# A change to a kernel

A Trainium2 kernel in raw Bass. Each change is traced through the code before it is run; then its result is given, and at the end why.

## The inputs

From the reference program:

~~~python
kernel_name = 'mk_conv_attn_hybrid_d4_conv_nhwc128_d0c0c3'
~~~

The reference program's inputs, by name, type and shape:

~~~text
x: float32 [4, 64, 64, 128]
L0_conv_w_in: float32 [128, 512]
L0_conv_conv_w: float32 [3, 3, 1, 256]
L0_conv_conv_b: float32 [256]
L0_conv_w_xproj: float32 [256, 40]
L0_conv_w_dt: float32 [8, 256]
L0_conv_b_dt: float32 [256]
L0_conv_A_log: float32 [256, 16]
L0_conv_D_param: float32 [256]
L0_conv_ln_w: float32 [256]
L0_conv_ln_b: float32 [256]
L0_conv_w_out: float32 [256, 128]
L1_conv_W_in: float32 [512, 128]
L1_conv_conv_w: float32 [256, 1, 3, 3]
L1_conv_conv_b: float32 [256]
L1_conv_x_proj_w: float32 [4, 40, 256]
L1_conv_dt_proj_w: float32 [4, 256, 8]
L1_conv_dt_proj_b: float32 [4, 256]
L1_conv_A_logs: float32 [1024, 16]
L1_conv_Ds: float32 [1024]
L1_conv_ln_w: float32 [256]
L1_conv_ln_b: float32 [256]
L1_conv_W_out: float32 [128, 256]
L2_attn_W1: float32 [256, 16]
L2_attn_b1: float32 [16]
L2_attn_w2: float32 [16, 1]
L2_attn_b2: float32 [1]
L2_ffn_gate_w: float32 [64, 128]
L2_ffn_gate_b: float32 [64]
L2_ffn_weight1: float32 [64, 129, 512]
L2_ffn_weight2: float32 [64, 513, 128]
L3_attn_Wq: float32 [128, 128]
L3_attn_bq: float32 [128]
L3_attn_Wk: float32 [128, 128]
L3_attn_bk: float32 [128]
L3_attn_Wv: float32 [128, 128]
L3_attn_bv: float32 [128]
L3_ffn_gate_w: float32 [64, 128]
L3_ffn_gate_b: float32 [64]
L3_ffn_weight1: float32 [64, 129, 512]
L3_ffn_weight2: float32 [64, 513, 128]
~~~

## The kernel

This version passes the check below. Parts that the changes do not touch are left out, as marked.

~~~python
import math
from contextlib import ExitStack
import concourse.bass as bass
from concourse import mybir
ALU = mybir.AluOpType
ACT = mybir.ActivationFunctionType
F32 = mybir.dt.float32
BF16 = mybir.dt.bfloat16
P = 128
L = 4096
W = 64
DI = 256
NS = 16
R = 8
T = 512
NCH = L // T
# ... lines 17 to 25 stand in the diff
NQ = NS // 2
NGR = DI // HP
# ... lines 28 to 33 left out
Y0, B0, M0 = 0, 2, 6
def program(nc, t, res, cdram, out, batches):
    ctx = ExitStack()
    def sb(name, shape, dt=F32):
        return ctx.enter_context(nc.sbuf_tensor(name, shape, dt))
    with ctx:
        ps = ctx.enter_context(nc.psum_tensor("ps", [P, 8, T], F32))
        counting = []
        def sem(name, credit=True):
            s = ctx.enter_context(nc.semaphore(name))
            if credit:
                counting.append(s)
            return s
        ds = bass.ds
        ident = sb("ident", [P, P])
        pair = sb("pair", [P, HP])
        anti = sb("anti", [P, HP])
# ... lines 51 to 54 left out
        eps = sb("eps", [P, 2])
        lay = []
        for n, kk in ((0, 1), (1, K)):
# ... lines 58 to 64 stand in the diff
        xT = sb("xT", [P, L])
        V = sb("V", [P, 2, L])
        ypad = sb("ypad", [P, 2, PW * PW])
# ... lines 68 to 75 stand in the diff
            starts[name] = total
            total += words
        def region(name, words, skipped=0):
            return arena[:, starts[name] + skipped:starts[name] + skipped + words]
        def whole(name):
            return region(name, sizes[name])
        D = whole("D").rearrange("p (n j t) -> p n j t", n=NS, j=4)
        wide = whole("wide").rearrange("p (a g t) -> p a g t", a=2, g=NGR)
        square = whole("Cs").rearrange("p (a h t) -> p a h t", a=2, h=2)
# ... lines 85 to 92 stand in the diff
        cr = whole("cr")
        BTs = whole("BTs").rearrange("p (a x) -> p a x", a=2)
        carry = whole("carry").rearrange("p (k x) -> p k x", k=K)
        f_bias = region("du", L // I8)
# ... lines 97 to 103 stand in the diff
        w1f, w1g = sb("w1f", [P, P]), sb("w1g", [P, P])
        b1c, w2c, b2c = sb("b1c", [P, 1]), sb("w2c", [P, 1]), sb("b2c", [P, 1])
        own = sb("own", [P, I8])
        w2pick = sb("w2pick", [P, 4, 32])
        before = sb("before", [P, T + 3 * P], BF16)
# ... lines 109 to 111 left out
        tanh = [region("D", PASS, i * PASS) for i in range(8)]
        scores = whole("duT")
        scoresT = region("G", 4 * T)
# ... lines 115 to 118 left out
        def in_g(*shape):
# ... lines 120 to 122 left out
            return v if len(shape) == 1 else v.rearrange("p (a b) -> p a b", a=shape[0])
        moe = [dict(gw=in_g(E64), gb=in_g(1), b1=in_g(4, E64), b2=in_g(P)) for _ in range(2)]
# ... lines 125 to 128 left out
        s_w = sem("weights_loaded", False)
        s_const = sem("constants_made", False)
        s_aexp = sem("decay_rates_made", False)
        bar = sem("stage_ended", False)
# ... lines 133 to 138 stand in the diff
            scan_sems.append(s)
            return s
        xp_done, cr_done = scan_sem("xproj_done"), scan_sem("c_b_ranks_copied")
        bt_ps, bt_done, c_sent = scan_sem("b_turned_psum"), scan_sem("b_turned"), scan_sem("c_in_dram")
        dt_done, ar_done = scan_sem("dt_done"), scan_sem("abs_relu_done")
# ... lines 144 to 149 left out
        g_done, ysum_done, evac = scan_sem("g_done"), scan_sem("ysum_done"), scan_sem("y_kept")
        carried = scan_sem("carry_saved")
        c_ready = [scan_sem(f"c_loaded{x}") for x in range(NCS)]
# ... lines 153 to 158 left out
        k_mu, k_yc, k_sq, k_var, k_rs = sem("mu_done"), sem("centred"), sem("squared"), sem("var_done"), sem("rstd")
        k_yn, k_yl, k_yg, k_op, k_res = sem("normed"), sem("affine"), sem("gated"), sem("out_proj"), sem("residual")
        l_mu, l_c, l_sq, l_var, l_rs, l_n = (sem("ln_mean"), sem("ln_centred"), sem("ln_squared"), sem("ln_var"),
# ... lines 162 to 185 left out
        def settled(e):
            e.sem_inc(waits_taken, 1)
# ... lines 188 to 192 left out
        def turned(v):
            return v[:, :, ::-1] if len(v.shape) == 3 else v[:, ::-1]
        def image(k, c):
            if k % 2 == 0:
                a = c * T if k == 0 else (NCH - 1) * T - c * T
                return Y[:, :, a:a + T].rearrange("p s (a b) -> p s a b", a=ROWS)
            a = c * ROWS if k == 1 else W - ROWS - c * ROWS
            return Y.rearrange("p s (h w) -> p s w h", w=W)[:, :, a:a + ROWS, :]
        def order(ly, k, c, h):
            if k % 2 == 0:
                return V[:, h, c * T:c * T + T]
            if ly == 0:
                return V[:, h, :].rearrange("p (h w) -> p w h", w=W)[:, c * ROWS:c * ROWS + ROWS, :]
            return V[:, h, :].rearrange("p (a g h w) -> p g a w h", a=4, g=4, h=16)[:, c // 2, 2 * (c % 2):2 * (c % 2) + 2]
# ... lines 207 to 217 left out
        def plan(ly):
            return [Step(ly, it) for it in range(ITS)]
        def coming(its, st, ahead):
            nx = its[st.it + ahead] if st.it + ahead < ITS else None
            return nx if nx and nx.opens else None
        def built(ly, its, st, n):
            if n >= 2:
                nx = its[st.it + 1] if st.it + 1 < ITS else None
                return (nx, n - 2) if nx and nx.opens else None
            return (st, n + NS - 2) if st.it and st.opens else None
        def by_pool(ly, p, n):
            return n % 2 == 1 if p == 0 else ly == 1 and n in (0, 1, 9, 13, 14, 15)
# ... lines 230 to 237 stand in the diff
            x = B0 + 2 * (i % 2)
            return ps[:, x:x + 2, :].rearrange("p a t -> p (a t)").rearrange("p (t u) -> p u t", u=2)
        class Pe:
            def __init__(s, e):
                s.e = e
            def xproj(s, ly, st, used):
                e, w = s.e, lay[ly]
                if used:
                    e.wait_ge(dut_done, used)
# ... lines 247 to 270 stand in the diff
                e.wait_ge(delta_done, prepped)
                for j in range(4):
                    for h in range(2):
                        m = e.transpose(ps[:, M0 + j // 2, (j % 2) * 2 * P + h * P:(j % 2) * 2 * P + h * P + P],
                                        du[:, h, j * P:j * P + P], ident[:, :])
                m.then_inc(dut_ps, 1)
            def inputs(s, ly, st, n):
# ... lines 278 to 288 left out
                for j in range(4):
                    for u in range(2):
                        g = 2 * h + u
                        for r in range(2):
                            at = 2 * HP * 2 * (1 - r) + HP * (3 - j) if st.turn_b else 2 * HP * 2 * r + HP * j
                            for x in range(2):
# ... lines 295 to 306 stand in the diff
                    for h in range(2):
                        y = ps[:, Y0 + h, :]
                        v = order(1, k, c, h)
                        if len(v.shape) == 4:
                            y = y.rearrange("p (a b c) -> p a b c", a=2, b=16)
                        e.matmul(y, skip[:, k, h, :], v, start=False, stop=False)
            def ysum(s, ly, st, n):
                e, i = s.e, st.it * NS + n
# ... lines 315 to 325 stand in the diff
                                 start=(q == 0), stop=(q == NQ - 1))
                m.then_inc(ysum_done, 1)
            def run(s, ly):
# ... lines 329 to 332 left out
                s.turn_du(its[0], 1)
                s.inputs(ly, its[0], 0)
# ... lines 335 to 340 stand in the diff
                    for n in range(NS):
                        if n + 1 < NS:
# ... lines 343 to 362 stand in the diff
            def copy_rows(s, st):
                e, p = s.e, st.p
# ... lines 365 to 371 stand in the diff
                e.activation(BTs[:, p % 2, :], ps[:, M0, 0:4 * NS], ACT.Copy).then_inc(bt_done, 1)
            def diagonal(s, ly, st, n):
# ... lines 374 to 377 left out
                for x in range(4):
                    i = e.activation(D[:, n, x, :], anti[:, :] if st.turn_b else pair[:, :], ACT.Copy,
                                     scale=BTs[:, p % 2, NS * x + n:NS * x + n + 1])
                i.then_inc(d_act, 1)
# ... lines 382 to 394 stand in the diff
                e.activation(tmp[:, :, :], tmp[:, :, :], ACT.Exp, scale=-1.0).then_inc(ex_done, 1)
            def log(s, st):
# ... lines 397 to 399 left out
                e.activation(ps[:, M0:M0 + 2, :], tmp[:, :, :], ACT.Ln, bias=1.0)
            def square(s, st, turned_du):
# ... lines 402 to 404 left out
                e.activation(du[:, :, :], tmp[:, :, :], ACT.Square, scale=math.sqrt(0.5)).then_inc(lnsq_done, 1)
            def copy_du(s, st):
                e, it = s.e, st.it
                e.wait_ge(dut_ps, it + 1)
                if it >= 2:
# ... lines 410 to 421 stand in the diff
                    return
                e.wait_ge(scan_done, 2 * i + 2)
                x = 2 * (i % NHS)
                e.activation(carry[:, st.k, 2 * n:2 * n + 2], H[:, x:x + 2, T - 1], ACT.Copy).then_inc(carried, 1)
            def decays(s, ly, st, n):
# ... lines 427 to 430 left out
                for u in range(2):
                    j = it * TILES + 2 * n + u
                    if j >= NA:
                        e.wait_ge(scan_done, j - NA + 1)
                    g = 2 * h + u
                    d = wide[:, st.p % 2, g, :]
                    e.activation(decay[:, j % NA, :], turned(d) if st.turn_b else d, ACT.Exp,
                                 scale=w["na"][:, st.kw, g, q:q + 1]).then_inc(a_ready, 1)
            def run(s, ly):
# ... lines 440 to 457 left out
                for st in its:
                    nx = its[st.it + 1] if st.it + 1 < ITS else None
                    prep, late = coming(its, st, 2), coming(its, st, 1)
                    for n in range(NS):
                        if n + 2 < NS:
                            s.decays(ly, st, n + 2)
                        elif nx:
# ... lines 465 to 467 left out
                        elif ly == 0 and st.it:
                            s.keep_state(its[st.it - 1], NS - 1)
# ... lines 470 to 483 stand in the diff
                            s.copy_rows(prep)
                        if prep and n == 15:
                            s.abs_relu(ly, prep, 0)
# ... lines 487 to 494 stand in the diff
            def softplus_max(s, st):
                e, p = s.e, st.p
                e.wait_ge(w_done, p + 1)
                e.tensor_tensor(ps[:, M0:M0 + 2, :], ps[:, M0:M0 + 2, :], du[:, :, :], ALU.max).then_inc(mx_done, 1)
            def softplus_add(s, st):
                e, p = s.e, st.p
                e.wait_ge(mx_done, p + 1)
                e.tensor_tensor(delta[:, p % 2], ps[:, M0:M0 + 2, :], delta[:, p % 2], ALU.add).then_inc(delta_done, 1)
            def scan(s, ly, st, n, h):
# ... lines 504 to 508 left out
                if h == 0 and i >= NHS:
                    e.wait_ge(g_done, i - NHS + 1)
                    if s.saved(i - NHS):
                        e.wait_ge(carried, s.saved(i - NHS))
                first = zero[:, :]
                if st.c:
                    first = carry[:, st.k if ly == 0 else 0, 2 * n + h:2 * n + h + 1]
                e.tensor_tensor_scan(H[:, 2 * (i % NHS) + h, :], decay[:, j % NA, :], b_pair(i)[:, h, :], first,
                                     ALU.mult, ALU.add).then_inc(scan_done, 1)
# ... lines 518 to 520 left out
            def keep_state(s, ly, st, n):
                e, i = s.e, st.it * NS + n
                if st.last or ly == 0:
                    return
                e.wait_ge(scan_done, 2 * i + 2)
# ... lines 526 to 538 stand in the diff
                        e.wait_ge(evac, st.it)
                    e.tensor_tensor(m, m, y, ALU.add).then_inc(evac, 1)
            def run(s, ly):
# ... lines 542 to 544 left out
                for st in its:
                    prep = coming(its, st, 1)
                    for n in range(NS):
                        s.scan(ly, st, n, 0)
                        if n:
# ... lines 550 to 564 stand in the diff
            def small(s, st):
                e, p = s.e, st.p
                e.wait_ge(lnsq_done, p + 1)
                e.tensor_tensor(du[:, :, :], tmp[:, :, :], du[:, :, :], ALU.subtract).then_inc(w_done, 1)
            def inputs(s, ly, st):
# ... lines 570 to 573 left out
                for h in range(2):
                    u = order(ly, st.k % 2, st.nat, h)
# ... lines 576 to 589 left out
            def diagonal(s, ly, st, n):
# ... lines 591 to 594 left out
                src = BTs[:, p % 2, n::NS].rearrange("p (j o) -> p j o", o=1).to_broadcast([P, 4, HP])
                mask = (anti if st.turn_b else pair)[:, :].rearrange("p (o t) -> p o t", o=1).to_broadcast([P, 4, HP])
                e.tensor_tensor(D[:, n], mask, src, ALU.mult).then_inc(d_pool, 1)
            def weigh(s, st, n):
                e, i = s.e, st.it * NS + n
                g = i // 2
                if n % 2 == 0:
                    e.wait_ge(c_ready[g % NCS], 32 * (g // NCS + 1))
                e.wait_ge(scan_done, 2 * i + 2)
                if i >= NGS:
                    e.wait_ge(ysum_done, i - NGS + 1)
                c = Cs[:, g % NCS:g % NCS + 1, :]
                c = turned(c) if st.turn_b else c
                e.tensor_tensor(G[:, 2 * (i % NGS):2 * (i % NGS) + 2, :], H[:, 2 * (i % NHS):2 * (i % NHS) + 2, :],
                                c.to_broadcast([P, 2, T]), ALU.mult).then_inc(g_done, 1)
# ... lines 610 to 629 left out
        class Sync:
            def __init__(s, e):
                s.e = e
            def send_c(s, ly, st):
                e, p = s.e, st.p
                e.wait_ge(cr_done, p + 1)
                if p >= 3:
# ... lines 637 to 643 stand in the diff
                    e.wait_ge(c_sent, 32 * (st.p + 1))
                if g >= NCS:
                    e.wait_ge(g_done, 2 * (g - NCS) + 2)
                x = g % NCS
                for u in range(2):
                    e.dma_start(Cs[HP * u:HP * u + HP, x, :], cdram[st.p % 3][2 * q + u:2 * q + u + 1, :].partition_broadcast(HP)).then_inc(c_ready[x], 16)
            def spread(s, ly, st):
                e, p = s.e, st.p
                e.wait_ge(delta_done, p + 1)
                if p >= 2:
                    e.wait_ge(scan_done, TILES * (st.it - (K if ly == 0 else 1)))
                for x in range(2):
                    for u in range(2):
                        e.dma_start(wide[HP * x:HP * x + HP, p % 2, u::2, :], delta[HP * u:HP * u + HP, p % 2, :, :]).then_inc(rep_done, 16)
# ... lines 658 to 677 left out
        def dve_front(e, ly, q):
# ... lines 679 to 706 left out
            for p in range(CP):
# ... lines 708 to 711 left out
                dst = acc[:, p % 2, :].rearrange("p (a b) -> p a b", a=16)
                for tap in range(9):
                    src = padv[:, 1, 16 * p + tap // 3:16 * p + tap // 3 + 16, tap % 3:tap % 3 + W]
# ... lines 715 to 756 left out
        def act_front(e, ly, q):
            w = lay[ly]
            e.wait_ge(gn_v, of(q, 2, 4))
            e.activation(gn[:, 6:7], gn[:, 4:5], ACT.Ln, bias=eps[:, 0:1]).then_inc(gn_a, 1)
            e.wait_ge(gn_a, of(q, 0, 2))
            e.activation(gn[:, 6:7], gn[:, 6:7], ACT.Exp, scale=-0.5).then_inc(gn_a, 1)
            e.wait_ge(border, of(q, 0, 1))
            for c in range(NCH):
                for h in range(2):
                    e.wait_ge(pr_done, of(q, 2 * c + h, 2 * NCH))
                    e.activation(padv[:, h, 1 + ROWS * c:1 + ROWS * c + ROWS, 1:1 + W],
                                 ps[:, 2 + 2 * (c % 2) + h, :].rearrange("p (a b) -> p a b", a=ROWS),
                                 ACT.Copy).then_inc(pad_done, 1)
            def silu(dst_h, row, rows, src, bias):
                if ly == 0:
                    e.activation(V[:, dst_h, row * W:(row + rows) * W], src, ACT.Silu, bias=bias).then_inc(silu_done, 1)
                else:
                    hg, wh = row // 16, row % 16
                    v = V[:, dst_h, hg * 1024:hg * 1024 + 1024].rearrange("p (g a b) -> p a g b", g=4, a=16)
                    e.activation(v[:, wh:wh + rows], src.rearrange("p (a g b) -> p a g b", a=rows, g=4),
                                 ACT.Silu, bias=bias).then_inc(silu_done, 1)
            for h, c in turns:
                if h == 0:
                    e.wait_ge(cv_done, of(q, c, NCH))
                    silu(0, ROWS * c, ROWS, ps[:, 6 + c % 2, :], w["cb"][:, 0:1])
                else:
                    e.wait_ge(cvd_done, of(q, 9 * c + 8, 9 * CP))
                    silu(1, 16 * c, 16, acc[:, c % 2, :], 0.0)
        def dve_back(e, ly, q):
# ... lines 786 to 791 stand in the diff
            def centre(c):
                e.wait_ge(k_mu, of(q, c, NCH))
                if c >= 2:
                    e.wait_ge(k_yn, of(q, 2 * (c - 2) + 1, 2 * NCH))
                for h in range(2):
                    e.tensor_tensor(yc[:, c % 2, h, :], Y[:, h, c * T:c * T + T], ps[:, c % 2, :], ALU.subtract).then_inc(k_yc, 1)
            def norm(c):
                e.wait_ge(k_rs, of(q, 2 * c + 1, 2 * NCH))
# ... lines 800 to 806 stand in the diff
                e.tensor_tensor(yn[:, c % 2], yn[:, c % 2], V[:, :, c * T:c * T + T], ALU.mult).then_inc(k_yg, 1)
            def add(c):
                e.wait_ge(k_op, of(q, c, NCH))
                e.tensor_tensor(xT[:, c * T:c * T + T], xT[:, c * T:c * T + T], ps[:, 4 + c % 2, :], ALU.add).then_inc(k_res, 1)
# ... lines 811 to 819 left out
        def pe_back(e, ly, q):
# ... lines 821 to 836 left out
            def var(c):
                e.wait_ge(k_sq, of(q, c, NCH))
                if c >= 2:
                    e.wait_ge(k_rs, of(q, 2 * (c - 2), 2 * NCH))
# ... lines 841 to 857 left out
        def act_back(e, ly, q):
# ... lines 859 to 863 left out
            settled(e)
            e.preload_act_table_set("natural_log_exp_and_others")
            def squared(c):
# ... lines 867 to 869 left out
                e.activation(square[:, c % 2], delta[:, c % 2], ACT.Square).then_inc(k_sq, 1)
            def rstd(c):
# ... lines 872 to 880 stand in the diff
                    e.activation(normed[:, c % 2, h, :], normed[:, c % 2, h, :], ACT.Identity, scale=w["lw"][:, h:h + 1],
                                 bias=w["lb"][:, h:h + 1]).then_inc(k_yl, 1)
# ... lines 883 to 889 left out
        def ln_pe(e, q, src):
            def mu(c):
                if c >= 2:
                    e.wait_ge(l_c, of(q, c - 2, NCH))
                e.matmul(ps[:, c % 2, :], mean128[:, :].to_broadcast([P, P]), src(c), start=True, stop=True).then_inc(l_mu, 1)
            def var(c):
                e.wait_ge(l_sq, of(q, c, NCH))
                if c >= 2:
                    e.wait_ge(l_rs, of(q, 2 * (c - 2), 2 * NCH))
                e.matmul(ps[:, 2 + c % 2, :], mean128[:, :].to_broadcast([P, P]), tmp[:, c % 2, :], start=True, stop=True).then_inc(l_var, 1)
# ... lines 900 to 904 left out
        def ln_act(e, q, dst):
            for i in range(NCH + 1):
                if i < NCH:
# ... lines 908 to 910 left out
                    e.activation(tmp[:, i % 2, :], dst(i), ACT.Square).then_inc(l_sq, 1)
                if i >= 1:
                    c = i - 1
# ... lines 914 to 922 stand in the diff
                    e.wait_ge(l_mu, of(q, i, NCH))
                    e.tensor_tensor(dst(i), src(i), ps[:, i % 2, :], ALU.subtract).then_inc(l_c, 1)
# ... lines 925 to 931 stand in the diff
        passes = [(J, off, min(PASS, J * T - off)) for J in range(1, JB + 1) for off in range(0, J * T, PASS)]
# ... lines 933 to 935 left out
        def walk(e, b, run):
            np_, nb_ = 0, 0
            for J in range(1, JB + 1):
                mine = [x for x in passes if x[0] == J]
                settled(e)
# ... lines 941 to 968 left out
        def pe_attn(e, b):
            ln_pe(e, b, cols(xT))
            for c in range(NCH):
                e.wait_ge(l_n, of(b, c, NCH))
# ... lines 973 to 1031 left out
        def act_attn(e, b):
# ... lines 1033 to 1044 left out
            def block_(J, r, blk, mine, prev):
# ... lines 1046 to 1049 left out
                for i, (off, N, p, bank) in enumerate(mine):
                    if i:
                        prev = (J, blk, mine[i - 1])
                    for u in range(4):
                        e.wait_ge(sc_mm, val(p, 4, u) - 2)
                        for c in range(4):
                            e.activation(tanh[(4 * u + c) % NT][:, 0:N], a_g[:, off:off + N], ACT.Tanh,
                                         bias=row_bias[:, 4 * c + u:4 * c + u + 1]).then_inc(th_done, 1)
                        if prev and u == 0:
                            exp(prev)
            def exp(prev):
# ... lines 1061 to 1063 left out
                e.activation(scores[:, 0:N], ps[:, 0:N // T, :].rearrange("p a t -> p (a t)"), ACT.Exp,
                             bias=b2c[:, :]).then_inc(e_done, 1)
# ... lines 1066 to 1107 left out
        B = batches
# ... lines 1109 to 1233 left out
        class ActTail:
            def norm(s, e, q, b):
                ln_act(e, q, cols(img(b)))
            def logits(s, e, f):
                for b in range(B):
                    for c in range(NCH):
# ... lines 1240 to 1242 left out
                        e.activation(logit[a:a + E64, b // 2, c * T:c * T + T], ps[a:a + E64, c % 2, :], ACT.Identity,
                                     bias=moe[f]["gb"][a:a + E64, :]).then_inc(lg_rdy, 1)
# ... lines 1245 to 1284 left out
            def attend(s, e, b):
# ... lines 1286 to 1290 left out
                for c in range(NCH):
# ... lines 1292 to 1294 left out
                    e.activation(tmp[:, c % 2, :], ps[:, c % 2, :], ACT.Identity, scale=kvs[:, NCH:NCH + 1],
                                 bias=kvs[:, NCH + 1:NCH + 2]).then_inc(q_out, 1)
# ... lines 1297 to 1380 left out
        class SyncTail(PoolTail):
            def experts(s, e, f):
                m = f + 2
                def load(g, u):
# ... lines 1385 to 1389 left out
                    e.dma_start(slots[2 * u + 1].rearrange("p (e h) -> p e h", e=EG),
                                t[f"u2_{m}"][ds(EG * g, EG), 0:HID, :].rearrange("e (p c) o -> p e (c o)", c=4)).then_inc(d_w2[u], 16)
# ... lines 1392 to 1394 left out
        def tail(e, x, load, store):
# ... lines 1396 to 1405 left out
            for f in range(2):
# ... lines 1407 to 1416 left out
                for b in range(B):
# ... lines 1418 to 1421 left out
                    if f == 0:
# ... lines 1423 to 1426 left out
                        store(res, b)
# ... lines 1428 to 1434 left out
        def _(e):
            n = 0
            for ly, w in enumerate(lay):
# ... lines 1438 to 1445 stand in the diff
            assert n == N_WEIGHTS
            with e.Fori(0, batches) as b:
                e.dma_start(xT[:], t["xT"][ds(b, 1)].rearrange("a p l -> (a p) l")).then_inc(s_x, 16)
                e.wait_ge(s_x, b * 16 + 16)
# ... lines 1450 to 1458 stand in the diff
                e.wait_ge(s_store, b * 16 + 16)
                settled(e)
                barrier(e, b * (NSTG + 2) + (NSTG + 1))
            loads = [B * 16]
            def load(what, b):
                if what == "weights":
                    for dst, name in ((wq, "wq"), (wk, "wk"), (wv, "wv"), (qkvb, "qkvb")):
                        e.dma_start(dst, t[name]).then_inc(s_w, 16)
                    for m, w in zip((2, 3), moe):
                        for name in ("gw", "gb", "b1", "b2"):
                            e.dma_start(w[name], t[f"{name}_{m}"]).then_inc(s_w, 16)
                    e.wait_ge(s_w, 16 * (N_WEIGHTS + 12))
                else:
                    e.dma_start(xT[:], res[b]).then_inc(s_x, 16)
# ... lines 1473 to 1475 left out
            def store(dst, b):
                e.dma_start(dst[b], xT[:]).then_inc(s_store, 16)
# ... lines 1478 to 1481 left out
        def _(e):
            e.memset(ident[:], 0.0).then_inc(s_const, 1)
# ... lines 1484 to 1488 left out
            e.memset(eps[:, 0:1], 1e-5).then_inc(s_const, 1)
            e.memset(eps[:, 1:2], 1e-10).then_inc(s_const, 1)
# ... lines 1491 to 1493 left out
            for s in counting:
                e.nop().then_inc(s, CR)
# ... lines 1496 to 1498 left out
            e.affine_select(out=anti[:], in_=anti[:], compare_op=ALU.not_equal, fill=1.0, base=1 - HP,
                            pattern=[[1, HP]], channel_multiplier=1).then_inc(s_const, 1)
# ... lines 1501 to 1528 left out
        def _(e):
            e.wait_ge(s_w, 16 * N_WEIGHTS)
            for ly, w in enumerate(lay):
                e.tensor_scalar(w["na"][:], w["na"][:], 85.0, None, ALU.min).then_inc(s_aexp, 1)
                kk = w["kk"]
# ... lines 1534 to 1559 left out
        def _(e):
# ... lines 1561 to 1563 left out
            for ly, w in enumerate(lay):
                e.activation(w["na"][:], w["na"][:], ACT.Exp).then_inc(s_aexp, 1)
# ... lines 1566 to 1584 left out
        def _(e):
            e.wait_ge(s_w, 16 * N_WEIGHTS)
            x = Pe(e)
            with e.Fori(0, batches) as b:
# ... lines 1589 to 1595 left out
                    barrier(e, b * (NSTG + 2) + (3 + 3 * ly))
                pe_attn(e, b)
# ... lines 1598 to 1604 stand in the diff
    from concourse import mybir as _mybir
    from concourse.bass_utils import run_bass_kernel_spmd as _run
    i = {k: np.asarray(v) for k, v in inputs.items()}
    B = i["x"].shape[0]
    def halves(a):
        return a.reshape(a.shape[0], 2, P, -1).transpose(2, 0, 1, 3)
    def pairs(a):
        return a.reshape(a.shape[0], NGR, HP, NQ, 2).transpose(4, 2, 0, 1, 3).reshape(P, a.shape[0], NGR, NQ)
    def c_b_ranks(a):
        return np.concatenate([a[..., R + NS:], a[..., R:R + NS], a[..., :R]], axis=-1)
    a = {"xT": i["x"].reshape(B, L, P).transpose(0, 2, 1)}
# ... lines 1616 to 1655 left out
    res = nc.dram_tensor("residual_dram", (B, P, L), _mybir.dt.float32, kind="Internal").ap()
# ... lines 1657 to 1660 left out
~~~

## The check

Each version is built for the chip and then run in the instruction-level simulator with its race detector on. The run must end, and the outputs must be finite and agree with the reference within bounds. A version can fail by a data race, a semaphore race, a deadlock, NaN or inf, wrong values, a read of memory that it has not written, or a refusal by the build. The simulator fills memory that was never written with NaN and refuses most reads of bytes that still belong to an earlier tile.

## Change 1, to the kernel above

~~~diff
--- before.py
+++ after.py
@@ -17,9 +17,10 @@
 TILES = 2 * NS
 K = 4
 ITS = K * NCH
-NA, NHS, NGS, NCS = 6, 3, 3, 4
+NA, NHS, NGS, NCS = 6, 4, 6, 4
 PW = W + 2
 CR = 64
+LAG = (1, 1, 1, 2, 2, 1, 1, 1, 1, 1, 2, 1, 2, 1, 2, 1)
 ROWS = T // W
 XR = 40
 HP = P // 2
@@ -58,7 +59,7 @@
             lay.append(dict(
                 kk=kk,
                 win=sb(f"win{n}", [P, 2 * DI]), cw=sb(f"cw{n}", [P, 2, 9]), cb=sb(f"cb{n}", [P, 2]),
-                wx=sb(f"wx{n}", [P, kk, 2, XR]), wdt=sb(f"wdt{n}", [XR, kk, DI]),
+                wx=sb(f"wx{n}", [P, kk, 2, XR]), wdt=sb(f"wdt{n}", [CR + XR, kk, DI]),
                 dtb=sb(f"dtb{n}", [P, kk, 2]), na=sb(f"na{n}", [P, kk, NGR, NQ]),
                 dd=sb(f"dd{n}", [P, kk, 2]), dsum=sb(f"dsum{n}", [P, 2, 2]),
                 lw=sb(f"lw{n}", [P, 2]), lb=sb(f"lb{n}", [P, 2]), wo=sb(f"wo{n}", [P, 2, P])))
@@ -68,8 +69,8 @@
         Y = ypad[:, :, 0:L]
         skip = ypad[:, :, L:L + 2 * P].rearrange("p d (h e) -> p d h e", h=2)
         dall = sb("dall", [P, 2])
-        sizes = dict(D=NS * 4 * HP, Cs=NCS * T, delta=4 * T, wide=2 * NGR * T, tmp=2 * T, H=2 * NHS * T, G=2 * NGS * T, a=NA * T,
-                     duT=4 * T, du=2 * T, cr=T, BTs=2 * 4 * NS, carry=K * TILES)
+        sizes = dict(D=NS * 4 * HP, Cs=NCS * T, delta=4 * T, wide=2 * NGR * T, tmp=2 * T, H=6 * T, G=6 * T, a=NA * T,
+                     duT=4 * T, du=2 * T, cr=T // 2, BTs=2 * 4 * NS, carry=K * TILES, spare=T // 2)
         arena = sb("arena", [P, sum(sizes.values())])
         starts, total = {}, 0
         for name, words in sizes.items():
@@ -85,8 +86,9 @@
         Cs = whole("Cs").rearrange("p (n t) -> p n t", t=T)
         delta = whole("delta").rearrange("p (a h t) -> p a h t", a=2, h=2)
         tmp = whole("tmp").rearrange("p (h t) -> p h t", h=2)
-        H = whole("H").rearrange("p (n t) -> p n t", t=T)
-        G = whole("G").rearrange("p (n t) -> p n t", t=T)
+        rstds = whole("H").rearrange("p (n t) -> p n t", t=T)
+        H = xT[:, :].rearrange("p (n t) -> p n t", t=T)
+        G = arena[:, starts["H"]:starts["H"] + 2 * NGS * T].rearrange("p (n t) -> p n t", t=T)
         decay = whole("a").rearrange("p (n t) -> p n t", t=T)
         duT = whole("duT").rearrange("p (a j d) -> p a j d", a=2, j=4)
         du = whole("du").rearrange("p (h t) -> p h t", h=2)
@@ -97,7 +99,7 @@
         row_bias = sb("row_bias", [P, A16])
         stats = sb("stats", [P, NCH, 6])
         gn = sb("gn", [P, 8])
-        xn = G[:, 0:2, :]
+        xn = region("G", 2 * T).rearrange("p (n t) -> p n t", t=T)
         diag = region("a", 9 * P).rearrange("p (a t) -> p a t", a=9)
         acc = region("H", 4 * T).rearrange("p (b t) -> p b t", b=2)
         normed = whole("duT").rearrange("p (a h t) -> p a h t", a=2, h=2)
@@ -133,6 +135,8 @@
         waits_taken = sem("waits_taken", False)
         s_x = sem("image_loaded", False)
         s_store = sem("result_stored", False)
+        x_kept = sem("image_kept_in_dram", False)
+        x_back = [sem(f"image_back{c}", False) for c in range(NCH)]
         scan_sems = []
         def scan_sem(name):
             s = sem(name, False)
@@ -230,8 +234,6 @@
         def built_count(ly, p, n):
             own = by_pool(ly, p, n)
             return sum(1 for x in range(p * NS + n + 1) if by_pool(ly, x // NS, x % NS) == own)
-        def by_block(v):
-            return v.rearrange("p (r j t) -> p j r t", r=2, j=4)
         def blocks(v):
             return v.rearrange("p (j r t) -> p j r t", r=2, j=4)
         def b_pair(i):
@@ -247,24 +249,31 @@
                 kx = st.k % 2 if ly == 1 else 0
                 cx = st.nat if ly == 1 else st.c
                 for h in range(2):
-                    src, dst = order(ly, kx, cx, h), ps[0:XR, M0, :]
-                    if len(src.shape) == 4:
-                        dst = dst.rearrange("p (a b c) -> p a b c", a=2, b=16)
-                    m = e.matmul(dst, w["wx"][:, st.kw, h, :], src, start=(h == 0), stop=(h == 1))
+                    src = order(ly, kx, cx, h)
+                    for r in range(2):
+                        dst = ps[CR * r:CR * r + XR, M0, 0:T // 2]
+                        if len(src.shape) == 4:
+                            half, dst = src[:, r], dst.rearrange("p (b c) -> p b c", b=16)
+                        else:
+                            half = src[:, T // 2 * r:T // 2 * r + T // 2]
+                        m = e.matmul(dst, w["wx"][:, st.kw, h, :], half, start=(h == 0), stop=(h == 1))
                 m.then_inc(xp_done, 1)
             def turn_b(s, st):
                 e = s.e
-                e.wait_ge(ar_done, 2 * st.p + 1)
+                e.wait_ge(ar_done, 2 * st.p + 2)
                 for j in range(4):
-                    m = e.matmul(ps[:, M0, NS * j:NS * j + NS], cr[0:32, j * P:j * P + P], ident[0:32, NS:2 * NS],
-                                 start=True, stop=True)
+                    for r in range(2):
+                        m = e.matmul(ps[HP * r:HP * r + HP, M0, NS * j:NS * j + NS], cr[CR * r:CR * r + 32, j * HP:j * HP + HP],
+                                     ident[CR * r:CR * r + 32, CR * r + NS:CR * r + 2 * NS], start=True, stop=True)
                 m.then_inc(bt_ps, 1)
             def dt(s, ly, st):
                 e, w = s.e, lay[ly]
                 e.wait_ge(cr_done, st.p + 1)
                 for h in range(2):
-                    e.matmul(by_block(ps[:, M0 + h, :]), w["wdt"][32:XR, st.kw, h * P:h * P + P], cr[32:XR, :],
-                             start=True, stop=True).then_inc(dt_done, 1)
+                    for r in range(2):
+                        m = e.matmul(ps[:, M0 + r, T // 2 * h:T // 2 * h + T // 2], w["wdt"][CR * r + 32:CR * r + XR, st.kw, h * P:h * P + P],
+                                     cr[CR * r + 32:CR * r + XR, :], start=True, stop=True)
+                m.then_inc(dt_done, 1)
             def turn_du(s, st, prepped):
                 e = s.e
                 e.wait_ge(du_done, 2 * st.it + 2)
@@ -295,12 +304,6 @@
                                 m = e.matmul(b[HP * x:HP * x + HP, u, at:at + HP], duT[HP * r:HP * r + HP, it % 2, j, g * HP:g * HP + HP],
                                              D[HP * r:HP * r + HP, 2 * q + x, j, :], start=True, stop=True)
                 m.then_inc(b_ready, 1)
-            def kept(s, st):
-                e, k, c = s.e, st.k, st.c
-                for h in range(2):
-                    y = ps[:, Y0 + h, :]
-                    y = turned(y) if st.back else y
-                    e.matmul(y.rearrange("p (a b) -> p a b", a=ROWS), ident[:, :], image(k, c)[:, h], start=False, stop=False)
             def skipped(s, st):
                 e, k, c = s.e, st.k, st.c
                 if k < 2:
@@ -315,11 +318,6 @@
                 q, h = n // 2, n % 2
                 if n == 0 and st.it:
                     e.wait_ge(evac, st.it)
-                if n == NS // 2:
-                    if ly == 0:
-                        s.kept(st)
-                    else:
-                        s.skipped(st)
                 e.wait_ge(g_done, i + 1)
                 for u in range(2):
                     m = e.matmul(ps[HP * u:HP * u + HP, Y0 + h, :], pair[:, :], G[:, 2 * (i % NGS) + u, :],
@@ -335,6 +333,7 @@
                 if its[1].opens:
                     s.xproj(ly, its[1], 1)
                     s.dt(ly, its[1])
+                summed = 0
                 for st in its:
                     nx = its[st.it + 1] if st.it + 1 < ITS else None
                     prep, late = coming(its, st, 2), coming(its, st, 1)
@@ -343,20 +342,23 @@
                             s.inputs(ly, st, n + 1)
                         elif nx:
                             s.inputs(ly, nx, 0)
-                        if late and n == 0:
+                        if late and n == 1:
                             s.turn_b(late)
+                        if ly == 1 and n == 7:
+                            s.skipped(st)
                         if nx and n == 10:
                             s.turn_du(nx, nx.p + 1)
                         if prep and n == 12:
                             s.xproj(ly, prep, st.it + 2)
                         if prep and n == 14:
                             s.dt(ly, prep)
-                        if n >= 2:
-                            s.ysum(ly, st, n - 2)
-                        elif st.it:
-                            s.ysum(ly, its[st.it - 1], n + NS - 2)
-                s.ysum(ly, its[-1], NS - 2)
-                s.ysum(ly, its[-1], NS - 1)
+                        to = st.it * NS + n - 1 - LAG[n]
+                        while summed < to:
+                            s.ysum(ly, its[summed // NS], summed % NS)
+                            summed += 1
+                while summed < ITS * NS:
+                    s.ysum(ly, its[summed // NS], summed % NS)
+                    summed += 1
         class Act:
             def __init__(s, e):
                 s.e = e
@@ -365,7 +367,7 @@
                 e.wait_ge(xp_done, p + 1)
                 if p:
                     e.wait_ge(c_sent, 32 * p)
-                e.activation(blocks(cr[0:XR, :]), by_block(ps[0:XR, M0, :]), ACT.Copy).then_inc(cr_done, 1)
+                e.activation(cr[0:CR + XR, :], ps[0:CR + XR, M0, 0:T // 2], ACT.Copy).then_inc(cr_done, 1)
             def copy_b(s, st):
                 e, p = s.e, st.p
                 e.wait_ge(bt_ps, p + 1)
@@ -382,13 +384,14 @@
             def abs_relu(s, ly, st, h):
                 e, p = s.e, st.p
                 bias = lay[ly]["dtb"][:, st.kw, h:h + 1]
-                e.wait_ge(dt_done, 2 * p + h + 1)
+                e.wait_ge(dt_done, p + 1)
                 if h == 0 and p:
                     e.wait_ge(delta_done, p)
                 if h == 0 and p >= 2:
                     e.wait_ge(rep_done, 64 * (p - 1))
-                e.activation(tmp[:, h, :], ps[:, M0 + h, :], ACT.Abs, bias=bias)
-                e.activation(delta[:, p % 2, h, :], ps[:, M0 + h, :], ACT.Relu, bias=bias).then_inc(ar_done, 1)
+                raw = ps[:, M0:M0 + 2, T // 2 * h:T // 2 * h + T // 2]
+                e.activation(tmp[:, h, :].rearrange("p (r t) -> p r t", r=2), raw, ACT.Abs, bias=bias)
+                e.activation(delta[:, p % 2, h, :].rearrange("p (r t) -> p r t", r=2), raw, ACT.Relu, bias=bias).then_inc(ar_done, 1)
             def exp(s, st):
                 e, p = s.e, st.p
                 e.wait_ge(ar_done, 2 * p + 2)
@@ -410,12 +413,6 @@
                     e.wait_ge(b_ready, NS * (it - 1))
                 e.activation(duT[:, it % 2].rearrange("p j d -> p (j d)"), ps[:, M0:M0 + 2, :].rearrange("p a t -> p (a t)"),
                              ACT.Copy).then_inc(dut_done, 1)
-            def keep_y(s, st):
-                e = s.e
-                e.wait_ge(ysum_done, NS * (st.it + 1))
-                y = ps[:, Y0:Y0 + 2, :]
-                y = turned(y) if st.back else y
-                e.activation(image(st.k, st.c), y.rearrange("p s (a b) -> p s a b", a=ROWS), ACT.Copy).then_inc(evac, 1)
             def keep_state(s, st, n):
                 e, i = s.e, st.it * NS + n
                 if st.last:
@@ -470,14 +467,12 @@
                         if late and n == 0:
                             s.abs_relu(ly, late, 1)
                         if late and n == 1:
-                            s.copy_b(late)
                             s.exp(late)
                         if late and n == 2:
+                            s.copy_b(late)
                             s.log(late)
                         if late and n == 3:
                             s.square(late, st.it + 1)
-                        if ly == 0 and st.it and n == 2:
-                            s.keep_y(its[st.it - 1])
                         if nx and n == 11:
                             s.copy_du(nx)
                         if prep and n == 13:
@@ -487,8 +482,6 @@
                         made = built(ly, its, st, n)
                         if made and not by_pool(ly, made[0].p, made[1]):
                             s.diagonal(ly, *made)
-                if ly == 0:
-                    s.keep_y(its[-1])
         class Dve:
             def __init__(s, e):
                 s.e = e
@@ -526,13 +519,13 @@
                 x = 2 * (i % NHS)
                 e.tensor_reduce(carry[:, 0, 2 * n:2 * n + 2], H[:, x:x + 2, T - 1:T],
                                 axis=mybir.AxisListType.X, op=ALU.add).then_inc(carried, 1)
-            def keep_y(s, st):
+            def keep_y(s, ly, st):
                 e = s.e
                 e.wait_ge(ysum_done, NS * (st.it + 1))
                 y = ps[:, Y0:Y0 + 2, :]
                 y = (turned(y) if st.back else y).rearrange("p s (a b) -> p s a b", a=ROWS)
                 m = image(st.k, st.c)
-                if st.k == 0:
+                if ly == 1 and st.k == 0:
                     e.tensor_copy(m, y).then_inc(evac, 1)
                 else:
                     if st.it:
@@ -550,15 +543,14 @@
                             s.keep_state(ly, st, n - 1)
                         elif st.it:
                             s.keep_state(ly, its[st.it - 1], NS - 1)
-                        if ly == 1 and st.it and n == 2:
-                            s.keep_y(its[st.it - 1])
+                        if st.it and n == 3:
+                            s.keep_y(ly, its[st.it - 1])
                         s.scan(ly, st, n, 1)
                         if prep and n == 6:
                             s.softplus_max(prep)
                         if prep and n == 7:
                             s.softplus_add(prep)
-                if ly == 1:
-                    s.keep_y(its[-1])
+                s.keep_y(ly, its[-1])
         class Pool:
             def __init__(s, e):
                 s.e = e
@@ -637,7 +629,7 @@
                     e.wait_ge(g_done, NS * (st.it - 2 * (K if ly == 0 else 1)))
                 for r in range(2):
                     e.dma_start(cdram[p % 3].rearrange("n (r j t) -> n r j t", r=2, j=4)[:, r],
-                                blocks(cr[0:NS, :])[:, :, r, :]).then_inc(c_sent, 16)
+                                cr[CR * r:CR * r + NS, :].rearrange("p (j t) -> p j t", j=4)).then_inc(c_sent, 16)
             def load_c(s, st, q):
                 e, g = s.e, st.it * (NS // 2) + q
                 if q == 0 and st.opens:
@@ -786,6 +778,7 @@
             for c in range(NCH):
                 if c >= 2:
                     e.wait_ge(zp, of(q, 2 * (c - 2) + 1, 2 * NCH))
+                e.wait_ge(x_back[c], q * 16 + 16)
                 e.tensor_scalar(xn[:, c % 2, :], xT[:, c * T:c * T + T], gn[:, 6:7], gn[:, 7:8],
                                 ALU.mult, ALU.add).then_inc(zx, 1)
             yc, yn = delta, normed
@@ -800,7 +793,7 @@
                 if c >= 2:
                     e.wait_ge(k_op, of(q, c - 2, NCH))
                 for h in range(2):
-                    e.tensor_tensor(yn[:, c % 2, h, :], yc[:, c % 2, h, :], H[:, c % 2, :], ALU.mult).then_inc(k_yn, 1)
+                    e.tensor_tensor(yn[:, c % 2, h, :], yc[:, c % 2, h, :], rstds[:, c % 2, :], ALU.mult).then_inc(k_yn, 1)
             def gate(c):
                 for h in range(2):
                     e.wait_ge(k_yl, of(q, 2 * c + h, 2 * NCH))
@@ -872,9 +865,9 @@
                 e.wait_ge(k_var, of(q, c, NCH))
                 if c >= 2:
                     e.wait_ge(k_yn, of(q, 2 * (c - 2) + 1, 2 * NCH))
-                e.activation(H[:, 2 + c % 2, :], ps[:, 2 + c % 2, :], ACT.Ln, bias=eps[:, 0:1]).then_inc(k_rs, 1)
+                e.activation(rstds[:, 2 + c % 2, :], ps[:, 2 + c % 2, :], ACT.Ln, bias=eps[:, 0:1]).then_inc(k_rs, 1)
                 e.wait_ge(k_rs, of(q, 2 * c, 2 * NCH))
-                e.activation(H[:, c % 2, :], H[:, 2 + c % 2, :], ACT.Exp, scale=-0.5).then_inc(k_rs, 1)
+                e.activation(rstds[:, c % 2, :], rstds[:, 2 + c % 2, :], ACT.Exp, scale=-0.5).then_inc(k_rs, 1)
             def affine(c):
                 for h in range(2):
                     e.wait_ge(k_yn, of(q, 2 * c + h, 2 * NCH))
@@ -914,9 +907,9 @@
                     e.wait_ge(l_var, of(q, c, NCH))
                     if c >= 2:
                         e.wait_ge(l_n, of(q, c - 2, NCH))
-                    e.activation(H[:, 2 + c % 2, :], ps[:, 2 + c % 2, :], ACT.Ln, bias=eps[:, 0:1]).then_inc(l_rs, 1)
+                    e.activation(rstds[:, 2 + c % 2, :], ps[:, 2 + c % 2, :], ACT.Ln, bias=eps[:, 0:1]).then_inc(l_rs, 1)
                     e.wait_ge(l_rs, of(q, 2 * c, 2 * NCH))
-                    e.activation(H[:, c % 2, :], H[:, 2 + c % 2, :], ACT.Exp, scale=-0.5).then_inc(l_rs, 1)
+                    e.activation(rstds[:, c % 2, :], rstds[:, 2 + c % 2, :], ACT.Exp, scale=-0.5).then_inc(l_rs, 1)
         def ln_dve(e, q, src, dst):
             for i in range(NCH + 1):
                 if i < NCH:
@@ -925,7 +918,7 @@
                 if i >= 1:
                     c = i - 1
                     e.wait_ge(l_rs, of(q, 2 * c + 1, 2 * NCH))
-                    e.tensor_tensor(dst(c), dst(c), H[:, c % 2, :], ALU.mult).then_inc(l_n, 1)
+                    e.tensor_tensor(dst(c), dst(c), rstds[:, c % 2, :], ALU.mult).then_inc(l_n, 1)
         def cols(v):
             return lambda c: v[:, c * T:c * T + T]
         JB = L // T
@@ -1438,8 +1431,9 @@
                 for name in ("win", "cw", "cb", "wx", "dtb", "na", "dd", "lw", "lb", "wo"):
                     e.dma_start(w[name][:], t[f"{name}{ly}"]).then_inc(s_w, 16)
                     n += 1
-                e.dma_start(w["wdt"][32:XR], t[f"wdt{ly}"]).then_inc(s_w, 16)
-                n += 1
+                for r in range(2):
+                    e.dma_start(w["wdt"][CR * r + 32:CR * r + XR], t[f"wdt{ly}"]).then_inc(s_w, 16)
+                    n += 1
             for dst, name in ((w1f, "w1f"), (w1g, "w1g"), (b1c, "b1c"), (w2c, "w2c"), (b2c, "b2c")):
                 e.dma_start(dst[:], t[name]).then_inc(s_w, 16)
                 n += 1
@@ -1450,9 +1444,16 @@
                 settled(e)
                 barrier(e, b * (NSTG + 2))
                 for ly in range(2):
+                    source = (t["xT"], res)[ly][ds(b, 1)].rearrange("a p l -> (a p) l")
+                    if ly == 1:
+                        e.dma_start(source, xT[:]).then_inc(x_kept, 16)
+                        e.wait_ge(x_kept, b * 16 + 16)
+                        settled(e)
                     barrier(e, b * (NSTG + 2) + (1 + 3 * ly))
                     Sync(e).run(ly)
                     barrier(e, b * (NSTG + 2) + (2 + 3 * ly))
+                    for c in range(NCH):
+                        e.dma_start(xT[:, c * T:c * T + T], source[:, c * T:c * T + T]).then_inc(x_back[c], 16)
                     barrier(e, b * (NSTG + 2) + (3 + 3 * ly))
                 barrier(e, b * (NSTG + 2) + NSTG)
                 e.dma_start(res[ds(b, 1)].rearrange("a p l -> (a p) l"), xT[:]).then_inc(s_store, 16)
@@ -1598,7 +1599,7 @@
                 barrier(e, b * (NSTG + 2) + NSTG)
                 barrier(e, b * (NSTG + 2) + (NSTG + 1))
             tail(e, PeTail(), lambda *a: None, lambda *a: None)
-N_WEIGHTS = 2 * 11 + 5
+N_WEIGHTS = 2 * 12 + 5
 def kernel(**inputs):
     import numpy as np
     import concourse.bacc as _bacc
~~~

### Trace

1. The hunks, in order.
 - Constants: NHS 3→4, NGS 3→6, new `LAG`.
 - `wdt` grows from 40 to 104 partitions.
 - Arena: H and G stay 6T each, `cr` becomes T/2, and `spare` T/2 is added.
 - Views: `rstds` takes the old H words, H becomes `xT`, and G spans the H+G words. `xn` keeps its address.
 - Semaphores: `x_kept` and eight `x_back` are new.
 - PE: xproj, turn_b and dt are split into halves r. `kept` is removed, `skipped` moves to n==7, and ysum is paced by `LAG`.
 - ACT: copy_rows, abs_relu and the place of copy_b change; its keep_y is removed.
 - DVE: keep_y now serves both layers. dve_back waits on `x_back`.
 - Sync: send_c changes, wdt loads twice, `x_kept` stores and `x_back` reloads. N_WEIGHTS becomes 2*12+5.
 - The layer-norm code uses `rstds`.

2. Arena. Before, H was 2*3*T = 6T, G was 6T and cr was T. Now they are 6T, 6T and T/2+T/2, so the total and every start are unchanged. G needs 2*6*T = 12T words from `starts["H"]`. The dict puts H directly before G, so this is exactly 12T. H uses slots `2 * (i % NHS) + h`, at most 7, and xT has 4096/512 = 8 slots. The printed remaining uses of H (scan, both keep_state, weigh) belong to the scan stage. Closed for printed lines.

3. Is xT intact where the residual needs it? Layer 0 scans overwrite it after stage barrier 1. After barrier 2, Sync reloads all eight chunks from `t["xT"]`. In dve_back, `e.wait_ge(x_back[c], q * 16 + 16)` precedes each read. The z loop covers c=0..7 before `add` reads or writes xT on the same engine. With q=0 the wait is 16, with q=1 it is 32, provided q counts image-layer pairs as `of(q, ...)` uses it. Each chunk has its own semaphore, so the Trainium skill's warning on two DMAs in flight sharing one semaphore does not bite.

4. Layer 1 source. `e.dma_start(source, xT[:]).then_inc(x_kept, 16)` follows barrier 3 of layer 0, hence DVE's `add`. The wait `b * 16 + 16` precedes barrier 4, after which scans write H. The front only reads xT alongside this DMA in the printed lines. The reload reads `res` after that wait. The later final store to `res` comes behind DVE's waits and a barrier. The old H readers (Pool, ACT, DVE) are separated from the reload by barrier `2 + 3 * ly`, whose body is left out. No disorder is shown.

5. xproj. r=0 writes PSUM partitions 0..39, r=1 writes 64..103, both in bank 6 columns 0..255. Do the two open groups clear each other? A start clears only the quadrants written: 0-1 for r=0, 2-3 for r=1. They are disjoint, so h=1 accumulates correctly. Shapes: layer 0 has kx=0 and a 2-D source, sliced 0:256 and 256:512. Layer 1 odd k gives [P,2,16,16], and `src[:, r]` is [P,16,16] against dst (16,16). The 3-D form from `order(0, odd)` is never requested, since kx is 0 for ly 0.

6. copy_rows reads partitions 0..103, including 40..63, which xproj does not write. Are these unwritten? Conv in the front filled `ps[:, 6 + c % 2, :]`, and act_front reads all its partitions. Later turn_du fills all partitions of bank 6, and xproj waits dut_done. The bytes are old but written and ordered. cr rows 40..63 are consumed by nobody: send_c takes 64r..64r+15, turn_b 64r..64r+31, dt 64r+32..64r+39.

7. Time order. cr[64r+rank, 64j+t] is time 256r+64j+t. send_c writes it into `[:, r]` of (r j t), natural order. turn_b sends block j half r to partitions 64r.., columns 16j..; the old block had partitions (r t), the same. For r=1, `ident[64:96, 80:96]` selects ranks 16..31. dt puts r in bank M0+r and h in column half; abs_relu regroups [P,2,256] into tmp and delta as (r t). All agree.

8. Array positions. dt uses row starts 32 and 96 with K=8, both operands equal; the skill's tensor-engine page admits 0/32/64/96. Row tile 32 always writes bank 6 and row tile 96 bank 7, so no bank is shared. turn_b has row tiles 0 and 64 both writing bank 6, but in quadrants 0-1 and 2-3. The PSUM page quotes AWS as forbidding different row tiles in one bank at once, while its measured error concerns one bank × quadrant. This remains the open hardware-rule risk; the printed lines do not show how the simulator judges it.

9. Both dt banks now hold both h, so turn_b must wait for both abs_relu calls: `wait_ge(ar_done, 2 * st.p + 2)`. ACT's second abs_relu is at n=0, PE's turn_b at n=1, ACT's copy_b at n=2 before log overwrites bank 6. The first next-step diagonal is built at n=2, after copy_b. dt increments once per p, and abs_relu waits p+1. ACT's prologue order, copy_b against abs_relu 1, is left out. Order abs_relu 0, copy_b, abs_relu 1 would block for ever; nothing printed shows that order.

10. ysum pacing. `to` minus 16*it for n=0..15 is -2,-1,0,0,1,3,4,5,6,7,7,9,9,11,11,12. At n=2 the previous iteration's last sum is issued, with inputs(3) already queued. DVE runs scan(3,0), then keep_y waiting 16*it, then scan(3,1). At n=4 PE's ysum 0 waits evac >= it, supplied by that keep_y. inputs(5) precedes that ysum and needs at most step 3's scans, of which scan(3,1) follows keep_y, without needing n=4's sums. No cycle. Trip it=0 starts at -2 and issues nothing before n=4; after the last trip, the tail loop sums 12..15.

11. Six G slots: weigh i waits ysum_done i-5. At PE n=10, seven sums are reached, letting Pool reach i=11, ahead of need. Scan i waits g_done i-3 in four pairs. Both distances match their slot counts, and load_c's waits are untouched.

12. `skipped` at n=7: after n=6, summed is 4, so both banks 0 and 1 have had their start sums and evac was waited. It adds with start=False, before sums 14 and 15. Correct.

13. Removal of `kept`: layer 0 formerly added Y through PE for every k, including 0, so Y was already initialised. DVE now adds for k=0 in layer 0 because only `ly == 1 and st.k == 0` copies. Chaining waits `evac, st.it`. One PSUM input and one SBUF input are legal. evac still gains one per iteration.

14. Weights: ten names plus two wdt loads make 12 per layer, plus five: 29, the constant. Rows 32..39 and 96..103 are loaded before dt reads them.

15. The counts, layouts and lifetimes agree. Riskiest new access: H scans over xT, closed by `x_kept`, the barriers and `e.wait_ge(x_back[c], q * 16 + 16)`. Remaining doubts are the shared bank in turn_b, a first-prologue deadlock and omitted uses of H. The forecast is a pass.

Verdict before the run: it passes the check (chance of passing: 77 in 100).

### Result

The version passed the check. It also gave the right result on a Trainium2 chip.

## Why change 1 passed

A near version failed with a data race:

~~~text
PsumBankConflict: PSUM bank conflict (core 0): PE WRITE(ps) and the earlier Activation READ(ps) both use PSUM bank 6, partitions 0-31, and nothing orders them: the earlier instruction is Activation instruction #37 and engine PE is only synchronized with Activation instructions through #35.
Prior Instruction I-19221 : ACT Activation out=[dt.float32@arena_set+6656:[[26368, 128], [1, 512]]] in=[dt.float32@ps_set+3328:[[4096, 128], [512, 2], [1, 256]], dt.float32@dtb0_set+1:[[2, 128], [1, 1]], 1, 0] func=ActivationFunctionType.Relu  update:S[abs_relu_done]++1
[cut]
~~~

From that version to this one (the hunks that bear on the fault; 5 others are left out):

~~~diff
--- before.py
+++ after.py
@@ -261,5 +261,5 @@
             def turn_b(s, st):
                 e = s.e
-                e.wait_ge(ar_done, 2 * st.p + 1)
+                e.wait_ge(ar_done, 2 * st.p + 2)
                 for j in range(4):
                     for r in range(2):
@@ -343,5 +343,5 @@
                         elif nx:
                             s.inputs(ly, nx, 0)
-                        if late and n == 0:
+                        if late and n == 1:
                             s.turn_b(late)
                         if ly == 1 and n == 7:
@@ -468,7 +468,7 @@
                             s.abs_relu(ly, late, 1)
                         if late and n == 1:
-                            s.copy_b(late)
                             s.exp(late)
                         if late and n == 2:
+                            s.copy_b(late)
                             s.log(late)
                         if late and n == 3:
~~~

Packing both `h` of `dt` into each of the two banks is where this could most easily break. `dt` now writes each `h` into columns of both banks `M0` and `M0 + 1`, so `abs_relu` for `h` = 1 still reads bank 6. `turn_b` then writes bank 6. The line that keeps this right is `e.wait_ge(ar_done, 2 * st.p + 2)`: each `abs_relu` increments `ar_done` once, on its Relu, so the count covers both reads.

The near version waited for `2 * st.p + 1`, which covers only `h` = 0. Its message names a Relu that reads `ps_set+3328`, which is 6·512 + 256: bank 6, the column half of `h` = 1. Its bias is `dtb0_set+1`, also `h` = 1. PE was synchronized only through #35, short of this Relu at #37. The PE writer is not named; it is likely the first `turn_b` matmul. The rule that an unordered pair of accesses by two engines on one bank and quadrant conflicts comes from the message and the PSUM page.

The passing version also moves `turn_b` to `n == 1` and `copy_b` to `n == 2`. `copy_b` still precedes `log`, which overwrites the bank. The wait gives the safety, and the moves give the later wait room.

The trace in hindsight. The forecast was right, and step 9 decided it: it named the doubled wait and its reason. Step 15 ranked the scans over xT as riskier, though the near version broke at `turn_b`. Step 10 is false in "11,11,12": at n = 15 the value is 15 - 1 - 1 = 13, so "the tail loop sums 12..15" should be 13..15. Step 11 is false in "letting Pool reach i=11": seven sums meet `i - NGS + 1` = i - 5 up to i = 12. Step 2 is false in "every start are unchanged": the total is unchanged, but `cr` shrinks by T/2 while `spare` comes last, so `BTs` and `carry` start T/2 = 256 words earlier. This is harmless, since their views are taken through `starts`. None of these slips changes the verdict. Steps 2, 3, 4 and 9 leaned on omitted lines. The pass rules out the prologue deadlock of step 9. It also shows that the checker accepts step 8's two row tiles in separate quadrants of bank 6. The chip gave the right result as well, which is one observation and no guarantee.

To carry over. When a matmul output is re-packed so that each half spans both PSUM banks, recount the waits of every later writer of either bank: a count that covered one reader may now need to cover both.
